# A change to a kernel

A Trainium2 kernel in raw Bass. Each change is traced through the code before it is run; then its result is given, and at the end why.

## The inputs

From the reference program:

~~~python
kernel_name = 'mk_seq_preln_d1_jaxref_r2_fc97ed'
_drawn_inputs = setup_inputs
def setup_inputs(seed: int=0):
    np.random.seed(seed)
    _w = jnp.asarray
    def _L0_attn_setup():
        import jax, jax.numpy as jnp
        import numpy as np
        EPS = 1e-08
        def unit_projection(x):
            f = jnp.fft.fft(x)
            f = f / (jnp.abs(f) + EPS)
            return jnp.fft.ifft(f).real
        def bind(a, b):
            return jnp.fft.ifft(jnp.fft.fft(a) * jnp.fft.fft(b)).real
        def unbind(s, a):
            return jnp.fft.ifft(jnp.fft.fft(s) * jnp.conj(jnp.fft.fft(a))).real
        key = jax.random.key(seed)
        B, S, D = (4, 2048, 512)
        ks = jax.random.split(key, 7)
        scale = 1.0 / np.sqrt(D)
        x = jax.random.normal(ks[0], (B, S, D), dtype=jnp.float32)
        Wq = jax.random.uniform(ks[1], (D, D), jnp.float32, -scale, scale)
        bq = jax.random.uniform(ks[2], (D,), jnp.float32, -scale, scale)
        Wk = jax.random.uniform(ks[3], (D, D), jnp.float32, -scale, scale)
        bk = jax.random.uniform(ks[4], (D,), jnp.float32, -scale, scale)
        Wv = jax.random.uniform(ks[5], (D, D), jnp.float32, -scale, scale)
        bv = jax.random.uniform(ks[6], (D,), jnp.float32, -scale, scale)
        return {'x': x, 'Wq': Wq, 'bq': bq, 'Wk': Wk, 'bk': bk, 'Wv': Wv, 'bv': bv}
    _L0_attn_in = _L0_attn_setup()
    def _L0_ffn_setup():
        import jax, jax.numpy as jnp
        import numpy as np
        DIM = 512
        DEPTH = 7
        PAR = 8
        N_NODES = 2 ** (DEPTH + 1) - 1
        WIDTH = PAR * N_NODES
        key = jax.random.key(seed)
        k1, k2, k3, k4 = jax.random.split(key, 4)
        init_k = float(np.sqrt(1.0 / DIM))
        init_k2 = float(np.sqrt(1.0 / ((DEPTH + 1) * PAR)))
        oldx = jax.random.normal(k1, (4, 1024, DIM), dtype=jnp.float32)
        W_in = jax.random.uniform(k2, (WIDTH, DIM), jnp.float32, -init_k, init_k)
        b_in = jax.random.uniform(k3, (WIDTH,), jnp.float32, -init_k, init_k)
        W_out = jax.random.uniform(k4, (DIM, WIDTH), jnp.float32, -init_k2, init_k2)
        return {'oldx': oldx, 'W_in': W_in, 'b_in': b_in, 'W_out': W_out}
    _L0_ffn_in = _L0_ffn_setup()
    _d = {'L0_attn_x': _L0_attn_in['x'], 'L0_attn_Wq': _L0_attn_in['Wq'], 'L0_attn_bq': _L0_attn_in['bq'], 'L0_attn_Wk': _L0_attn_in['Wk'], 'L0_attn_bk': _L0_attn_in['bk'], 'L0_attn_Wv': _L0_attn_in['Wv'], 'L0_attn_bv': _L0_attn_in['bv'], 'L0_ffn_W_in': _L0_ffn_in['W_in'], 'L0_ffn_b_in': _L0_ffn_in['b_in'], 'L0_ffn_W_out': _L0_ffn_in['W_out']}
    _x0 = _d['L0_attn_x']
    _d['L0_attn_x'] = jax.random.normal(jax.random.fold_in(jax.random.key(seed), 1), (2, 4096, 512), dtype=_x0.dtype)
    del _x0
    return _d
def setup_inputs(seed=0):
    import zlib
    import numpy as np
    out = dict(_drawn_inputs(seed))
    spreads = {}
    factors = {'L0_ffn_b_in': 5.354}
    for name, (base, spread) in spreads.items():
        noise = np.random.default_rng([zlib.crc32(name.encode()), seed]).standard_normal(out[name].shape)
        drawn = base * np.exp(spread * noise) if base else spread * noise
        out[name] = jnp.asarray(drawn.astype(out[name].dtype))
    for name, factor in factors.items():
        out[name] = (out[name] * factor).astype(out[name].dtype)
    return out
~~~

## The kernel

This version passes the check below. Parts that the changes do not touch are left out, as marked.

~~~python
from contextlib import ExitStack
import concourse.bass as bass
from concourse import mybir
P = 128
D = 512
KT = D // P
SEQ = 4096
TOK = 8192
T = 256
J = T // P
NB = TOK // T
SEQ_BLOCKS = SEQ // T
TREES = 8
NODES = 255
INNER = 127
GATHERED = (0, 1, 2)
LEAVES = len(GATHERED)
# ... lines 18 to 25 left out
ROW, ROW_BIAS, ROW_OUT = 1028, 512, 516
HB = D // 2
QI = D // 4 - 1
INSIDE = [*range(1, QI + 1, 2), *range(2, QI + 1, 2)]
# ... lines 30 to 36 left out
COS_EVEN, COS_ODD = slice(0, QI + 2), slice(QI + 2, 2 * QI + 3)
SIN_ODD, SIN_EVEN = slice(2 * QI + 3, 3 * QI + 4), slice(3 * QI + 4, D)
# ... lines 39 to 41 left out
F16 = mybir.dt.float16
# ... lines 43 to 45 left out
AX_X = mybir.AxisListType.X
RMAX = bass.bass_isa.ReduceOp.max
X_SCALE = 2.0 ** 11
LN_EPS = 1e-5
UNIT_EPS = 1e-8
ROOT_DOWN = 2.0 ** -28
# ... lines 52 to 59 left out
K, V, Q, G_IN, G_OUT = range(5)
GROUPS = 5
PIECES = 4
# ... lines 63 to 65 left out
def build(nc, x, wk, wv, wq, b_kvq, w_in_t, b_in_t, w_out_t, dft, eye, table_hi, table_lo, running_d,
          path_d, flags, keep_d, leaf_rows, leaf_ids, out):
    with ExitStack() as ctx:
        def sb(name, shape, dt=F32):
            return ctx.enter_context(nc.sbuf_tensor(name, shape, dt))
        def sem(name):
            return ctx.enter_context(nc.semaphore(name))
# ... lines 73 to 94 left out
        ln_eps = sb("ln_eps", [P, 1])
        root_warm = sb("root_warm", [P, 1])
        s_logit = sb("s_logit", [P, 1])
        s_act = sb("s_act", [P, 1])
        s_out = sb("s_out", [P, 1])
# ... lines 100 to 103 left out
        on_leaf = sb("on_leaf", [P, LEAVES, T], F16)
        leaf_row = sb("leaf_row", [P, LEAVES, J], U32)
        leaf_dot = sb("leaf_dot", [P, LEAVES, J])
        leaf_act = sb("leaf_act", [P, LEAVES, J])
# ... lines 108 to 115 left out
        def take(words):
            spot[0] += words
            return arena[:, spot[0] - words:spot[0]]
        raw = take(3 * 4 * T).rearrange("p (x c t) -> p x c t", x=3, c=4)
        sq = take(4 * T).rearrange("p (c t) -> p c t", c=4)
        mag = take(3 * 2 * T).rearrange("p (x c t) -> p x c t", x=3, c=2)
        prod = take(8 * T).rearrange("p (m c t) -> p m c t", m=4, c=2)
        cum = take(4 * T).rearrange("p (c t) -> p c t", c=4)
# ... lines 124 to 143 stand in the diff
        sp_hat = sb("sp_hat", [P, J, 3])
# ... lines 145 to 150 left out
        mv1 = sb("mv1", [P, J, 2])
        rs1 = sb("rs1", [P, J])
        st2 = sb("st2", [P, J, 6])
        mv2 = sb("mv2", [P, J, 2])
        rs2 = sb("rs2", [P, J])
# ... lines 156 to 167 left out
        fb_s = sb("fb_s", [P, KT, 3])
# ... lines 169 to 177 stand in the diff
        proj_in = [sem(f"proj_in{q}") for q in range(3)]
        win_in = sem("win_in")
# ... lines 180 to 198 left out
        consts_done = sem("consts_done")
# ... lines 200 to 203 left out
        wout_hi_done = sem("wout_hi_done")
        wout_lo_done = sem("wout_lo_done")
        x_loaded = sem("x_loaded")
        xr_ready = sem("xr_ready")
        ln1_stat = sem("ln1_stat")
        ln1_mv = sem("ln1_mv")
        ln1_std = sem("ln1_std")
        ln1_rstd = sem("ln1_rstd")
        ln1_shift = sem("ln1_shift")
        ln1_done = sem("ln1_done")
        xn1_hi_ready = sem("xn1_hi_ready")
        xn1_lo_ready = sem("xn1_lo_ready")
        xt_ready = sem("xt_ready")
# ... lines 217 to 236 left out
        bound = sem("bound")
# ... lines 238 to 245 left out
        idft_full = sem("idft_full")
        odd_ready = sem("odd_ready")
        folded = sem("folded")
        x1_unfolded = sem("x1_unfolded")
        x1_ready = sem("x1_ready")
        ln2_stat = sem("ln2_stat")
        ln2_mv = sem("ln2_mv")
        ln2_std = sem("ln2_std")
        ln2_rstd = sem("ln2_rstd")
# ... lines 255 to 260 stand in the diff
        act_ready = sem("act_ready")
# ... lines 262 to 264 left out
        leaf_row_ready = sem("leaf_row_ready")
        leaf_fetched = [sem(f"leaf_fetched{g}") for g in range(LEAVES)]
        leaf_dot_ready = sem("leaf_dot_ready")
        leaf_act_ready = sem("leaf_act_ready")
        leaf_added = sem("leaf_added")
        a_hi_ready = sem("a_hi_ready")
        a_lo_ready = sem("a_lo_ready")
        out_full = sem("out_full")
        y_ready = sem("y_ready")
# ... lines 274 to 289 left out
        def _(sp):
            w_out_v = w_out_t.rearrange("(m p) d -> p m d", p=P)
            def transpose(j, dst, done):
                sp.dma_start_transpose(out=dst[:, j].rearrange("p h k t -> p (h k) t"),
                                       in_=xn_pair[:, j].rearrange("p h d -> p (h d)")).then_inc(done, 16)
# ... lines 295 to 302 left out
            def first():
# ... lines 304 to 321 left out
                for j in range(J):
# ... lines 323 to 336 stand in the diff
                    sp.wait_ge(x_loaded, loaded)
                    sp.dma_start(xr, xa).then_inc(xr_ready, 16)
                if nxt:
                    sp.wait_ge(consts_done, 1)
# ... lines 341 to 364 stand in the diff
        @block.tensor
        def _(pe):
            def bias_fold():
                pe.wait_ge(dft_in, 16 * 2)
                pe.wait_ge(b_pair_ready, 1)
                for f in range(KT):
# ... lines 371 to 376 left out
                    mm = pe.matmul(bank_p[0][:, 6 * f:6 * f + 6], part[:, 1], pairs[1], start=False, stop=True)
# ... lines 378 to 385 left out
            def fold_tile(q, m):
                g = q * KT + m
                bank, d = fold_bank[g % FOLD_RING], slice(m * P, (m + 1) * P)
                if g >= FOLD_RING:
                    pe.wait_ge(wf_lo_done, g - FOLD_RING + 1)
                if m == 0:
                    pe.wait_ge(even_ready, q + 1)
                pe.matmul(bank[:, 0:EVEN_COLS], w_even[:, q, 0, d], dft_s[:, 0, 0:EVEN_COLS], start=True, stop=False)
                if m == 0:
                    pe.wait_ge(odd_rows_ready[q], 1)
                pe.matmul(bank[:, P:2 * P], w_odd[0:1, q, 1, d], ones[0:1, :], start=False, stop=False)
                pe.matmul(bank[:, 0:EVEN_COLS], w_even[:, q, 1, d], dft_s[:, 1, 0:EVEN_COLS], start=False, stop=True)
                pe.matmul(bank[:, EVEN_COLS:], w_odd[:, q, 0, d], dft_s[:, 0, EVEN_COLS:], start=True, stop=False)
                pe.matmul(bank[:, EVEN_COLS:], w_odd[:, q, 1, d], dft_s[:, 1, EVEN_COLS:], start=False,
                          stop=True).then_inc(fold_full, 1)
            def peaks_in_row(g):
                pe.wait_ge(peak_ready, 2 * (g - G_IN) + 1)
                pe.matmul(bank_l[3][0:1, 0:P], mxp[:, g:g + 1], ident[:, :], start=True, stop=True).then_inc(bound_full, 1)
            def peak_to_all(g):
                pe.wait_ge(peak_ready, 2 * (g - G_IN) + 2)
                pe.matmul(bank_l[3][:, 0:1], ones[0:1, :], top[0:1, g:g + 1], start=True, stop=True).then_inc(bound_full, 1)
# ... lines 407 to 432 left out
            def logits(i, t, c):
                if c == 0 and t == 0:
                    pe.wait_ge(x2t_ready, 16 * J * (i + 1))
                    if isinstance(i, int) and i == 0:
                        pe.wait_ge(win_hi_done, PIECES)
                        pe.wait_ge(win_lo_done, PIECES)
                        pe.wait_ge(grp_all, GROUPS)
                if c == 0 and t >= 4:
                    pe.wait_ge(a_lo_ready, TREES * i + t - 3)
                elif c == 0 and (not isinstance(i, int) or i):
# ... lines 443 to 449 stand in the diff
                        mm = pe.matmul(bank_l[t % 4][:, c * T:(c + 1) * T], a[:, k, w:w + P], x2t[:, :, b, k, :],
                                       start=(c == 0 and k == 0 and m == 0),
                                       stop=((t, c + 1) not in COLUMN and k == KT - 1 and m == 2))
                if (t, c + 1) not in COLUMN:
                    mm.then_inc(logit_full, 1)
            def counts(i, t):
                pe.wait_ge(dec_ready, TREES * i + t + 1)
                for c in range(2):
                    mm = pe.matmul(bank_l[t % 4][:, c * T:(c + 1) * T], path[:, c * P:(c + 1) * P],
                                   dec[:, t % HELD, :], start=False, stop=(c == 1), skip_group_check=True)
# ... lines 460 to 467 stand in the diff
            def nyquist_sums(n):
                pe.wait_ge(sp_kv_ready, n + 1)
                pe.matmul(sp_sums[:, 0:3], upper, sp_kv[:, 0:3], start=True, stop=False)
                pe.matmul(sp_sums[:, 0:3], full, sp_kv[:, 2:5], start=False, stop=True).then_inc(sp_sums_full, 1)
            def leaf_rows_of(i, rnd):
                if rnd:
                    pe.wait_ge(leaf_row_ready, len(ROUNDS) * i + rnd)
# ... lines 475 to 490 stand in the diff
                        pe.wait_ge(a_lo_ready, TREES * i + t + 1)
                    for m in [COLUMN[t, c] for c in range(2) if (t, c) in COLUMN]:
                        for a, w in ((a_hi, wout_hi), (a_hi, wout_lo), (a_lo, wout_hi)):
# ... lines 494 to 508 stand in the diff
                for c, cols in ((0, COS_EVEN), (1, COS_ODD), (2, SIN_EVEN), (3, SIN_ODD)):
                    pairs = [(z_hi[:, c, tok], tab_hi[:, cols]), (z_hi[:, c, tok], tab_lo[:, cols]),
                             (z_lo[:, c, tok], tab_hi[:, cols])]
                    last = products(bank_i[j][:, cols], pairs, None)
                last.then_inc(idft_full, 1)
# ... lines 514 to 516 left out
            def first():
# ... lines 518 to 526 left out
                fold_tile(K, 3)
                for m in range(KT):
                    fold_tile(V, m)
                bound_of(Q)
# ... lines 531 to 549 stand in the diff
                for j in range(J):
                    inverse_transform(j)
            def step(i, attn, nxt):
                n = i + 1
# ... lines 554 to 562 stand in the diff
                if attn:
# ... lines 564 to 580 left out
                counts(i, 5)
# ... lines 582 to 591 stand in the diff
            def std(n, mv, rs, have, done):
                act.wait_ge(have, J * (n + 1))
                act.activation(rs[:, :], mv[:, :, 1], ACT.Sqrt, bias=ln_eps[:, 0:1],
                               scale=X_SCALE ** -2).then_inc(done, 1)
            def shifted(n):
                act.wait_ge(ln1_shift, n - 1)
                act.wait_ge(xn1_lo_ready, J * n)
# ... lines 599 to 601 left out
            def nyquist_size(n):
                act.wait_ge(sp_rows_full, n + 1)
                act.activation(sp_size, sp_rows, ACT.Abs).then_inc(sp_abs_ready, 1)
            def z_high(n):
                act.wait_ge(z_sum, n + 1)
                act.activation(z_hi[:, 0:2, :], prod[:, 0], ACT.Copy).then_inc(z_hi_ready, 1)
                act.activation(z_hi[:, 2:4, :], prod[:, 2], ACT.Copy).then_inc(z_hi_ready, 1)
            def high(n, xn, normalised, done):
# ... lines 610 to 615 stand in the diff
                    ins = act.activation(raw[:, q, c, :], bank_p[0][:, c * T:(c + 1) * T], ACT.Identity,
                                         bias=bias_f[:, c, q:q + 1])
                ins.then_inc(raw_re, 1)
            def evac_im(n, q):
                act.wait_ge(proj_full, 6 * n + 2 * q + 2)
                if q == 0 and (not isinstance(n, int) or n):
                    act.wait_ge(sp_rows_full, n)
                act.activation(sp_raw[32 * q:32 * q + 1, :], bank_p[1][0:1, 0:T], ACT.Identity,
                               bias=bias_f[0:1, 2, q:q + 1])
                act.activation(raw[:, q, 2, :], bank_p[1][:, 0:T], ACT.Identity,
                               bias=bias_im0[:, q:q + 1], scale=flag[:, 0:1])
                act.activation(raw[:, q, 3, :], bank_p[1][:, T:2 * T], ACT.Identity,
                               bias=bias_f[:, 3, q:q + 1]).then_inc(raw_im, 1)
            def square(n, q):
                act.wait_ge(raw_re, 3 * n + q + 1)
                act.wait_ge(raw_im, 3 * n + q + 1)
                if q or not isinstance(n, int) or n:
                    act.wait_ge(ss_ready, 3 * n + q)
                act.activation(sq, raw[:, q], ACT.Square, scale=ROOT_DOWN).then_inc(sq_ready, 1)
            def root(n, q):
                act.wait_ge(ss_ready, 3 * n + q + 1)
                act.activation(mag[:, q], mag[:, q], ACT.Sqrt).then_inc(root_ready, 1)
# ... lines 638 to 643 left out
            def leaf_row_copy(i, rnd):
                act.wait_ge(leaf_row_full, len(ROUNDS) * i + rnd + 1)
                if not isinstance(i, int) or i:
                    for g in ROUNDS[rnd]:
# ... lines 648 to 654 stand in the diff
                    act.wait_ge(leaf_added, LEAVES * (i - 1) + g + 1)
                for j in range(J):
                    ins = act.activation(leaf_act[:, g, j:j + 1], leaf_dot[:, g, j:j + 1], ACT.Silu,
                                         bias=fetched[:, g, j, ROW_BIAS:ROW_BIAS + 1], scale=1.0 / X_SCALE)
                ins.then_inc(leaf_act_ready, 1)
            def silu(i, t):
                act.wait_ge(count_full, TREES * i + t + 1)
                for c in [c for c in range(2) if (t, c) in COLUMN]:
                    ins = act.activation(bank_l[t % 4][:, c * T:(c + 1) * T], bank_l[t % 4][:, c * T:(c + 1) * T],
# ... lines 664 to 680 left out
            def win_high(c):
                if c == 0:
                    act.wait_ge(proj_full, 1)
                weight_high(chunks(win_s)[c], chunks(win_hi.rearrange("p k w -> p (k w)"))[c], G_IN,
                            win_hi_done)
            def wout_high(c):
                if c == 0:
                    act.wait_ge(win_hi_done, PIECES)
                    act.wait_ge(win_lo_done, PIECES)
                weight_high(chunks(wout_s)[c], chunks(wout_hi.rearrange("p m d -> p (m d)"))[c], G_OUT,
                            wout_hi_done)
# ... lines 692 to 704 left out
            def first():
# ... lines 706 to 734 left out
                std(1, mv1, rs1, ln1_mv, ln1_std)
# ... lines 736 to 798 stand in the diff
                silu(i, 0)
# ... lines 800 to 807 left out
                leaf(i, 2)
# ... lines 809 to 816 stand in the diff
                    shifted(n + 1)
                    act.wait_ge(x2t_ready, 16 * J * (i + 1))
                    high(n + 1, xn1, ln1_done, xn1_hi_ready)
# ... lines 820 to 822 left out
                act_high(i, 5)
# ... lines 824 to 833 stand in the diff
            pool.memset(ones[:, :], 1.0).then_inc(cleared, 1)
            pool.memset(one[:, :], 1.0)
            pool.memset(ln_eps[:, :], LN_EPS * X_SCALE ** -2).then_inc(cleared, 1)
# ... lines 837 to 893 left out
            def held(value):
                return value if isinstance(value, int) else pool.snap(pool.to_reg(value))
# ... lines 896 to 926 left out
        def _(dve):
            def stats(n, src, st, mv, stat, done):
                for j in range(J):
                    ins = dve.bn_stats(st[:, j, :], src[:, j, :])
                ins.then_inc(stat, 1)
                if not isinstance(n, int):
                    dve.wait_ge(consts_done, 1)
                dve.wait_ge(stat, n + 1)
                for j in range(J):
                    dve.bn_aggr(mv[:, j, :], st[:, j, :]).then_inc(done, 1)
            def normalise(n, src, dst, mv, rs, std, rstd, done):
                dve.wait_ge(std, n + 1)
                dve.reciprocal(rs[:, :], rs[:, :]).then_inc(rstd, 1)
                dve.wait_ge(rstd, n + 1)
                for j in range(J):
                    dve.tensor_scalar(dst[:, j, :], src[:, j, :], mv[:, j, 0:1], rs[:, j:j + 1], ALU.subtract,
                                      ALU.mult).then_inc(done, 1)
            def next_stats(n):
                dve.wait_ge(x_loaded, 16 * (n + 1))
                stats(n, xa, st1, mv1, ln1_stat, ln1_mv)
# ... lines 947 to 952 left out
            def low_of(n, j, xn, have, done):
                dve.wait_ge(have, J * n + j + 1)
                dve.tensor_tensor(xn_pair[:, j, 1, :], xn[:, j, :], xn_pair[:, j, 0, :],
                                  ALU.subtract).then_inc(done, 1)
# ... lines 957 to 962 stand in the diff
            def kv_denominator(n):
                dve.wait_ge(den_ready, 2 * n + 1)
                dve.wait_ge(root_ready, 3 * n + V + 1)
                dve.scalar_tensor_tensor(out=mag[:, V], in0=mag[:, V], scalar=eps_s[:, V:V + 1], in1=mag[:, K],
# ... lines 967 to 970 left out
            def k_scale(n):
                dve.wait_ge(kv_rinv_ready, 2 * n + 2)
                for part in (slice(0, 2), slice(2, 4)):
                    ins = dve.scalar_tensor_tensor(out=raw[:, K, part], in0=raw[:, K, part], scalar=ROOT_DOWN,
# ... lines 975 to 995 left out
            def nyquist_carry(n):
                dve.wait_ge(sp_z_ready, n + 1)
                dve.tensor_scalar(sp_carry[:, :], sp_sums[:, J:J + 1], sp_carry[:, 0:1], keep[:, bass.ds(n + 1, 1)],
                                  ALU.add, ALU.mult).then_inc(sp_carry_ready, 1)
# ... lines 1000 to 1022 left out
            def act_low(i, t):
                dve.wait_ge(a_hi_ready, TREES * i + t + 1)
                wide = 1 if t in GATHERED else 2
                m = slice(COLUMN[t, 0], COLUMN[t, 0] + wide)
                dve.scalar_tensor_tensor(out=a_lo[:, m, :],
                                         in0=bank_l[t % 4][:, 0:wide * T].rearrange("p (c t) -> p c t", c=wide),
                                         scalar=s_act[:, 0:1], in1=a_hi[:, m, :], op0=ALU.mult,
# ... lines 1030 to 1049 stand in the diff
                bank = bank_i[j]
# ... lines 1051 to 1057 stand in the diff
                for part, sign in ((odds, ALU.subtract), (evens, ALU.add)):
                    up, down = cos[:, part], cos[:, QI + part.start:QI + part.stop]
                    dve.scalar_tensor_tensor(out=up, in0=ce[:, part], scalar=top, in1=co[:, part], op0=sign, op1=ALU.add)
                    dve.scalar_tensor_tensor(out=down, in0=ce[:, part], scalar=top, in1=co[:, part], op0=sign,
# ... lines 1062 to 1071 left out
                dve.tensor_tensor(xj[:, 2 * QI:edge], cos, sin, ALU.subtract).then_inc(x1_unfolded, 1)
                dve.wait_ge(x1_unfolded, J * i + j + 1)
                dve.scalar_tensor_tensor(out=xj, in0=xj, scalar=IDFT_SCALE, in1=xr[:, j, :], op0=ALU.mult,
                                         op1=ALU.add).then_inc(x1_ready, 1)
# ... lines 1076 to 1082 stand in the diff
                dve.tensor_tensor(w_even[:, q], wnat_s[:, q, 0:2], wnat_s[:, q, 2:4], ALU.add).then_inc(even_ready, 1)
            def peak_of(g, n):
                dve.tensor_reduce(mxp[:, g:g + 1], mx[:, g, 0:n], AX_X, ALU.max).then_inc(peak_ready, 1)
            def peak_row(g):
                dve.wait_ge(bound_full, 3 + 2 * (g - G_IN) + 1)
                dve.tensor_reduce(top[0:1, g:g + 1], bank_l[3][0:1, 0:P], AX_X, ALU.max).then_inc(peak_ready, 1)
# ... lines 1089 to 1110 left out
            def fold_low(g):
                q, m = g // KT, g % KT
                weight_low(fold_bank[g % FOLD_RING][:, :], wf_hi[:, q, m, :], wf_lo[:, q, m, :], q, wf_hi_done, g + 1,
                           wf_lo_done)
            def win_low(c):
                weight_low(chunks(win_s)[c], chunks(win_hi.rearrange("p k w -> p (k w)"))[c],
                           chunks(win_lo.rearrange("p k w -> p (k w)"))[c], G_IN, win_hi_done, c + 1, win_lo_done)
            def wout_low(c):
                weight_low(chunks(wout_s)[c], chunks(wout_hi.rearrange("p m d -> p (m d)"))[c],
                           chunks(wout_lo.rearrange("p m d -> p (m d)"))[c], G_OUT, wout_hi_done, c + 1,
                           wout_lo_done)
# ... lines 1122 to 1167 left out
            def first():
# ... lines 1169 to 1203 left out
                fold_low(7)
                dve.wait_ge(win_in, 16 * 3)
                dve.tensor_reduce(mx[:, G_IN, PIECES:PIECES + 1], bias_in[:, :, :].rearrange("p c t -> p (c t)"), AX_X,
                                  ALU.max, apply_absolute_value=True).then_inc(bias_peak_ready, 1)
# ... lines 1208 to 1245 stand in the diff
                scale_group(G_OUT)
# ... lines 1247 to 1267 stand in the diff
                decide(i, 0)
                if attn:
# ... lines 1270 to 1282 stand in the diff
                act_low(i, 1)
                if attn:
                    nyquist_inverse(n)
                    q_inverse(n, 0)
# ... lines 1287 to 1306 left out
                if attn:
                    carries(n)
                act_low(i, 6)
# ... lines 1310 to 1321 stand in the diff
def constants():
# ... lines 1323 to 1329 left out
    inside, even, odd = INSIDE, k[:P], k[P:]
# ... lines 1331 to 1408 left out
~~~

## The check

Each version is built for the chip and then run in the instruction-level simulator with its race detector on. The run must end, and the outputs must be finite and agree with the reference within bounds. A version can fail by a data race, a semaphore race, a deadlock, NaN or inf, wrong values, a read of memory that it has not written, or a refusal by the build. The simulator fills memory that was never written with NaN and refuses most reads of bytes that still belong to an earlier tile.

## Change 1, to the kernel above

~~~diff
--- before.py
+++ after.py
@@ -124,20 +124,21 @@
         z_hi = take(2 * T).bitcast(F16).rearrange("p (c t) -> p c t", c=4)
         z_lo = take(2 * T).bitcast(F16).rearrange("p (c t) -> p c t", c=4)
         x1 = take(J * D).rearrange("p (j d) -> p j d", j=J)
-        xn2 = take(J * D).rearrange("p (j d) -> p j d", j=J)
+        kept = take(J * D).rearrange("p (j d) -> p j d", j=J)
         abs_s = arena[:, spot[0] - 2 * J * D:spot[0]]
         xa = take(J * D).rearrange("p (j d) -> p j d", j=J)
         xr = take(J * D).rearrange("p (j d) -> p j d", j=J)
         xn1 = take(J * D).rearrange("p (j d) -> p j d", j=J)
         xt = take(4 * T).bitcast(F16).rearrange("p (j h k t) -> p j h k t", j=J, h=2, k=KT)
         ffn_spot = spot[0]
-        x2t = take(4 * T).bitcast(F16).rearrange("p (j h k t) -> p j h k t", j=J, h=2, k=KT)
         a_hi = take(DENSE * T // 2).bitcast(F16).rearrange("p (m t) -> p m t", m=DENSE)
         a_lo = take(DENSE * T // 2).bitcast(F16).rearrange("p (m t) -> p m t", m=DENSE)
         fetched = take(LEAVES * J * ROW).rearrange("p (g j w) -> p g j w", g=LEAVES, j=J)
+        x2t = take(4 * T).bitcast(F16).rearrange("p (j h k t) -> p j h k t", j=J, h=2, k=KT)
         y = fetched[:, LEAVES - 1, :, 0:D]
         xn_pair = sb("xn_pair", [P, J, 2, D], F16)
         odd = sb("odd", [P, J, 2 * QI + 2])
+        fold = sb("fold", [P, 4 * QI])
         dec = sb("dec", [P, HELD, T], BF16)
         sp_raw = sb("sp_raw", [96, T])
         sp_den = sb("sp_den", [P, J, 3])
@@ -169,9 +170,11 @@
         bank_p = [ctx.enter_context(nc.psum_tensor(f"bank_p{n}", [P, D], F32)) for n in range(2)]
         bank_l = [ctx.enter_context(nc.psum_tensor(f"bank_l{n}", [P, D], F32)) for n in range(4)]
         bank_i = [ctx.enter_context(nc.psum_tensor(f"bank_i{n}", [P, D], F32)) for n in range(J)]
-        sp_rows = bank_i[1][:, 0:3 * J].rearrange("p (j q) -> p j q", q=3)
-        sp_sums = bank_i[1][:, 8:8 + J + 1]
-        sp_size = bank_i[1][:, 16:16 + 3 * J].rearrange("p (j q) -> p j q", q=3)
+        xn2 = [bank_i[j][:, :] for j in range(J)]
+        total = [bank_l[2 + j][:, :] for j in range(J)]
+        sp_rows = bank_p[1][:, 0:3 * J].rearrange("p (j q) -> p j q", q=3)
+        sp_sums = bank_p[1][:, 8:8 + J + 1]
+        sp_size = bank_p[1][:, 16:16 + 3 * J].rearrange("p (j q) -> p j q", q=3)
         fold_bank = [*bank_l[0:3], *bank_i]
         const_in = sem("const_in")
         dft_in = sem("dft_in")
@@ -255,6 +258,8 @@
         ln2_done = sem("ln2_done")
         xn2_hi_ready = sem("xn2_hi_ready")
         xn2_lo_ready = sem("xn2_lo_ready")
+        xn2_kept = sem("xn2_kept")
+        total_begun = sem("total_begun")
         x2t_ready = sem("x2t_ready")
         logit_full = sem("logit_full")
         dec_ready = sem("dec_ready")
@@ -323,14 +328,19 @@
                     sp.wait_ge(proj_full, 6)
                     sp.wait_ge(xn1_lo_ready, J + j + 1)
                     transpose(j, xt, xt_ready)
+                for j in range(J):
+                    sp.wait_ge(xn2_lo_ready, j + 1)
+                    transpose(j, x2t, x2t_ready)
             def held(value):
                 return value if isinstance(value, int) else sp.snap(sp.to_reg(value))
             def step(i, attn, nxt):
                 n = i + 1
                 normalised, copied, loaded = held(J * (n + 1)), held(16 * (n + 1)), held(16 * (n + 1))
-                residual, first, second = held(J * i + J), held(J * i + 1), held(J * i + 2)
-                projected, classified = held(6 * n + 6), held(TREES * i)
+                residual = held(J * i + J)
+                projected, classified = held(6 * n + 6), held(TREES * (i + 1))
                 split1 = [held(J * (n + 1) + j + 1) for j in range(J)]
+                split2 = [held(J * n + j + 1) for j in range(J)]
+                results = [held(J * i + j + 1) for j in range(J)]
                 if attn:
                     sp.wait_ge(consts_done, 1)
                     sp.wait_ge(x1_ready, residual)
@@ -341,24 +351,20 @@
                     sp.wait_ge(ln1_done, normalised)
                     sp.wait_ge(xr_ready, copied)
                     sp.dma_start(xa, x_v[n + 1]).then_inc(x_loaded, 16)
-                for j, have in enumerate((first, second)):
-                    sp.wait_ge(consts_done, 1)
-                    if not isinstance(i, int) or i:
-                        sp.wait_ge(logit_full, classified)
-                    sp.wait_ge(xn2_lo_ready, have)
-                    if isinstance(i, int) and i == 0:
-                        sp.wait_ge(wout_hi_done, 1)
-                        sp.wait_ge(wout_lo_done, 1)
-                    transpose(j, x2t, x2t_ready)
-                if nxt:
                     for j in range(J):
                         sp.wait_ge(consts_done, 1)
                         sp.wait_ge(proj_full, projected)
                         sp.wait_ge(xn1_lo_ready, split1[j])
                         transpose(j, xt, xt_ready)
-                for j, have in enumerate((first, second)):
+                if attn:
+                    for j in range(J):
+                        sp.wait_ge(consts_done, 1)
+                        sp.wait_ge(logit_full, classified)
+                        sp.wait_ge(xn2_lo_ready, split2[j])
+                        transpose(j, x2t, x2t_ready)
+                for j in range(J):
                     sp.wait_ge(consts_done, 1)
-                    sp.wait_ge(y_ready, have)
+                    sp.wait_ge(y_ready, results[j])
                     sp.dma_start(out_v[i][:, j, :], y[:, j, :]).then_inc(y_stored, 16)
             steps(sp, first, step)
             sp.wait_ge(y_stored, 16 * J * NB)
@@ -443,7 +449,7 @@
                     if t < J:
                         pe.wait_ge(y_ready, J * (i - 1) + t + 1)
                     else:
-                        pe.wait_ge(a_lo_ready, TREES * (i - 1) + 5 + t)
+                        pe.wait_ge(leaf_added, LEAVES * i)
                 w = COLUMN[t, c] * P
                 for k in range(KT):
                     for m, (a, b) in enumerate(((win_hi, 0), (win_hi, 1), (win_lo, 0))):
@@ -460,8 +466,6 @@
                 mm.then_inc(count_full, 1)
             def nyquist_rows(n):
                 pe.wait_ge(raw_im, 3 * n + 3)
-                if not isinstance(n, int) or n:
-                    pe.wait_ge(x1_ready, J * n)
                 for j in range(J):
                     mm = pe.matmul(sp_rows[:, j, :], sp_raw[:, j * P:(j + 1) * P], row_of, start=True, stop=True)
                 mm.then_inc(sp_rows_full, 1)
@@ -475,16 +479,17 @@
                 for g in ROUNDS[rnd]:
                     pe.wait_ge(leaf_ready, LEAVES * i + g + 1)
                     for j in range(J):
-                        mm = pe.matmul(bank_i[0][:, J * g + j:J * g + j + 1], on_leaf[:, g, j * P:(j + 1) * P],
+                        mm = pe.matmul(bank_p[0][:, J * g + j:J * g + j + 1], on_leaf[:, g, j * P:(j + 1) * P],
                                        leaf_id[:, g:g + 1], start=True, stop=True)
                 mm.then_inc(leaf_row_full, 1)
-            def down(i, j):
+            def down(i, j, trees):
                 tok = slice(j * P, (j + 1) * P)
-                if isinstance(i, int) and i == 0:
+                if isinstance(i, int) and i == 0 and trees[0] == 0:
                     pe.wait_ge(wout_hi_done, PIECES)
                     pe.wait_ge(wout_lo_done, PIECES)
-                pe.wait_ge(a_lo_ready, TREES * i + 5 + j)
-                for t in range(TREES):
+                if trees[0] == 0:
+                    pe.wait_ge(a_lo_ready, TREES * i + 5 + j)
+                for t in trees:
                     if j == 0:
                         if t == 3:
                             counts(i, TREES - 1)
@@ -494,15 +499,17 @@
                             mm = pe.matmul(bank_l[j][:, :], a[:, m, tok], w[:, m, :],
                                            start=(m == 0 and a is a_hi and w is wout_hi),
                                            stop=(m == DENSE - 1 and a is a_lo))
-                mm.then_inc(out_full, 1)
+                if trees[-1] == TREES - 1:
+                    mm.then_inc(out_full, 1)
             def transform_back(i):
                 n = i + 1
                 pe.wait_ge(z_hi_ready, 2 * n + 2)
                 pe.wait_ge(z_lo_ready, 2 * n + 2)
                 pe.wait_ge(leaf_row_ready, len(ROUNDS) * (i + 1))
                 pe.wait_ge(sp_carry_ready, n + 1)
-                for j in range(J):
-                    pe.wait_ge(x1_ready, J * i + j + 1)
+                pe.wait_ge(x2t_ready, 16 * J * (i + 1))
+                pe.wait_ge(xn2_kept, J * (i + 1))
+                for j in range(J):
                     inverse_transform(j)
             def inverse_transform(j):
                 tok = slice(j * P, (j + 1) * P)
@@ -531,19 +538,17 @@
                 pe.wait_ge(xt_ready, 16 * J)
                 project(0, K)
                 fold_tile(Q, 0)
+                fold_tile(Q, 1)
                 project(0, V)
-                pe.wait_ge(win_in, 16 * 3)
-                for m in range(1, KT):
-                    fold_tile(Q, m)
-                peaks_in_row(G_IN)
+                fold_tile(Q, 2)
+                fold_tile(Q, 3)
                 project(0, Q)
-                peak_to_all(G_IN)
                 pe.wait_ge(const_in, 16 * N_CONST)
                 nyquist_rows(0)
-            def first_back():
+                pe.wait_ge(win_in, 16 * 3)
+                peaks_in_row(G_IN)
+                peak_to_all(G_IN)
                 nyquist_sums(0)
-                peaks_in_row(G_OUT)
-                peak_to_all(G_OUT)
                 pe.wait_ge(z_hi_ready, 2)
                 pe.wait_ge(z_lo_ready, 2)
                 pe.wait_ge(sp_carry_ready, 1)
@@ -554,9 +559,11 @@
                 if attn:
                     project(n, K)
                     project(n, V)
+                if isinstance(i, int) and i == 0:
+                    peaks_in_row(G_OUT)
+                    peak_to_all(G_OUT)
+                if attn:
                     project(n, Q)
-                if isinstance(i, int) and i == 0:
-                    first_back()
                 logits(i, 0, 0)
                 logits(i, 1, 0)
                 counts(i, 0)
@@ -582,10 +589,11 @@
                 counts(i, 6)
                 if attn:
                     nyquist_sums(n)
-                down(i, 0)
-                down(i, 1)
+                down(i, 0, range(TREES))
+                down(i, 1, range(0, 6))
                 if attn:
                     transform_back(i)
+                down(i, 1, range(6, TREES))
             steps(pe, first, step)
         @block.scalar
         def _(act):
@@ -610,6 +618,27 @@
                 for j in range(J):
                     act.wait_ge(normalised, J * n + j + 1)
                     act.activation(xn_pair[:, j, 0, :], xn[:, j, :], ACT.Copy).then_inc(done, 1)
+            def high2(n):
+                for j in range(J):
+                    act.wait_ge(ln2_done, J * n + j + 1)
+                    act.activation(xn_pair[:, j, 0, :], xn2[j], ACT.Copy).then_inc(xn2_hi_ready, 1)
+            def keep_rows(n):
+                if not isinstance(n, int) or n:
+                    act.wait_ge(leaf_dot_ready, LEAVES * n)
+                for j in range(J):
+                    act.wait_ge(xn2_lo_ready, J * n + j + 1)
+                    act.activation(kept[:, j, :], xn2[j], ACT.Copy).then_inc(xn2_kept, 1)
+            def begin_total(i):
+                act.wait_ge(a_lo_ready, TREES * (i + 1))
+                for j in range(J):
+                    act.activation(total[j], x1[:, j, :], ACT.Copy).then_inc(total_begun, 1)
+            def odd_copies(n):
+                for j in range(J):
+                    if not isinstance(n, int) or n:
+                        act.wait_ge(x1_unfolded, J * n)
+                    act.wait_ge(idft_full, J * n + j + 1)
+                    act.activation(odd[:, j, :], bank_i[j][:, COS_ODD.start:SIN_ODD.stop],
+                                   ACT.Copy).then_inc(odd_ready, 1)
             def evac_re(n, q):
                 act.wait_ge(proj_full, 6 * n + 2 * q + 1)
                 for c in range(2):
@@ -648,7 +677,7 @@
                         act.wait_ge(leaf_fetched[g], 16 * J * i)
                 g, n = ROUNDS[rnd][0], len(ROUNDS[rnd])
                 act.activation(leaf_row[:, g:g + n, :].rearrange("p g j -> p (g j)"),
-                               bank_i[0][:, J * g:J * (g + n)], ACT.Copy).then_inc(leaf_row_ready, 1)
+                               bank_p[0][:, J * g:J * (g + n)], ACT.Copy).then_inc(leaf_row_ready, 1)
             def leaf_silu(i, g):
                 act.wait_ge(leaf_dot_ready, LEAVES * i + g + 1)
                 if not isinstance(i, int) or i:
@@ -736,63 +765,45 @@
                 evac_re(0, Q)
                 evac_im(0, Q)
                 square(0, Q)
+                root(0, Q)
                 nyquist_size(0)
-                act.wait_ge(xt_ready, 16 * J)
-                high(1, xn1, ln1_done, xn1_hi_ready)
-                root(0, Q)
                 win_high(0)
                 win_high(1)
-                win_high(2)
-                win_high(3)
                 for c in range(PIECES):
                     wout_rows(c)
-                act.wait_ge(bound, 1)
-                for q in (K, V):
-                    evac_re(1, q)
-                    evac_im(1, q)
                 act.wait_ge(z_sum, 1)
                 act.activation(z_hi[:, 0:2, :], prod[:, 0], ACT.Copy).then_inc(z_hi_ready, 1)
                 act.activation(z_hi[:, 2:4, :], prod[:, 2], ACT.Copy).then_inc(z_hi_ready, 1)
-                evac_re(1, Q)
-                evac_im(1, Q)
+                act.wait_ge(xt_ready, 16 * J)
+                high(1, xn1, ln1_done, xn1_hi_ready)
+                win_high(2)
+                win_high(3)
+                odd_copies(0)
+                std(0, mv2, rs2, ln2_mv, ln2_std)
+                act.wait_ge(xt_ready, 16 * J * 2)
+                high2(0)
+                keep_rows(0)
             def step(i, attn, nxt):
                 n = i + 1
-                for j in range(J):
-                    if not isinstance(i, int) or i:
-                        act.wait_ge(x1_unfolded, J * i)
-                    act.wait_ge(idft_full, J * i + j + 1)
-                    act.activation(odd[:, j, :], bank_i[j][:, COS_ODD.start:SIN_ODD.stop],
-                                   ACT.Copy).then_inc(odd_ready, 1)
-                act.activation(root_warm[:, :], ln_eps[:, :], ACT.Sqrt)
-                begun = isinstance(i, int) and i == 0
-                if attn and not begun:
+                if attn:
                     evac_re(n, K)
                     evac_im(n, K)
-                if attn and not begun:
+                    square(n, K)
                     evac_re(n, V)
-                if attn:
-                    square(n, K)
-                std(i, mv2, rs2, ln2_mv, ln2_std)
-                if attn and not begun:
                     evac_im(n, V)
-                if attn:
-                    act.wait_ge(xt_ready, 16 * J * (n + 1))
-                high(i, xn2, ln2_done, xn2_hi_ready)
+                    root(n, K)
+                    square(n, V)
+                    evac_re(n, Q)
+                    root(n, V)
+                    evac_im(n, Q)
+                    square(n, Q)
+                if nxt:
+                    std(n + 1, mv1, rs1, ln1_mv, ln1_std)
+                if attn:
+                    root(n, Q)
                 if isinstance(i, int) and i == 0:
                     for c in range(PIECES):
                         wout_high(c)
-                if attn:
-                    square(n, V)
-                    root(n, K)
-                if attn and not begun:
-                    evac_re(n, Q)
-                if attn:
-                    root(n, V)
-                if attn and not begun:
-                    evac_im(n, Q)
-                if attn:
-                    square(n, Q)
-                    root(n, Q)
                 if isinstance(i, int) and i == 0:
                     act.wait_ge(ffn_consts_done, 1)
                     act.wait_ge(wout_lo_done, PIECES)
@@ -809,8 +820,6 @@
                 act_high(i, 2)
                 leaf_row_copy(i, 0)
                 silu(i, 3)
-                if nxt:
-                    std(n + 1, mv1, rs1, ln1_mv, ln1_std)
                 act_high(i, 3)
                 silu(i, 4)
                 if nxt:
@@ -824,10 +833,19 @@
                 act_high(i, 6)
                 silu(i, 7)
                 act_high(i, 7)
+                begin_total(i)
                 if attn:
                     z_high(n)
                 for g in range(LEAVES):
                     leaf_silu(i, g)
+                if attn:
+                    odd_copies(n)
+                    std(n, mv2, rs2, ln2_mv, ln2_std)
+                if nxt:
+                    act.wait_ge(xt_ready, 16 * J * (n + 2))
+                if attn:
+                    high2(n)
+                    keep_rows(n)
             steps(act, first, step)
         @block.gpsimd
         def _(pool):
@@ -957,6 +975,27 @@
             def low(n, xn, have, done):
                 for j in range(J):
                     low_of(n, j, xn, have, done)
+            def normalise2(n):
+                dve.wait_ge(ln2_std, n + 1)
+                dve.reciprocal(rs2[:, :], rs2[:, :]).then_inc(ln2_rstd, 1)
+                dve.wait_ge(ln2_rstd, n + 1)
+                for j in range(J):
+                    dve.tensor_scalar(xn2[j], x1[:, j, :], mv2[:, j, 0:1], rs2[:, j:j + 1], ALU.subtract,
+                                      ALU.mult).then_inc(ln2_done, 1)
+            def low2(n):
+                for j in range(J):
+                    dve.wait_ge(xn2_hi_ready, J * n + j + 1)
+                    dve.tensor_tensor(xn_pair[:, j, 1, :], xn2[j], xn_pair[:, j, 0, :],
+                                      ALU.subtract).then_inc(xn2_lo_ready, 1)
+            def residual_stats(n):
+                if not isinstance(n, int) or n:
+                    dve.wait_ge(total_begun, J * n)
+                for j in range(J):
+                    dve.wait_ge(idft_full, J * n + j + 1)
+                    dve.wait_ge(xr_ready, 16 * (n + 1))
+                    residual(n, j)
+                dve.wait_ge(x1_ready, J * n + J)
+                stats(n, x1, st2, mv2, ln2_stat, ln2_mv)
             def q_inverse(n, h):
                 dve.wait_ge(den_ready, 2 * n + 2)
                 dve.reciprocal(mag[:, Q, h], mag[:, Q, h]).then_inc(rinv_ready, 1)
@@ -1030,20 +1069,24 @@
                                          op1=ALU.subtract).then_inc(a_lo_ready, 1)
             def leaf_dots(i, g):
                 dve.wait_ge(leaf_fetched[g], 16 * J * (i + 1))
+                dve.wait_ge(xn2_kept, J * (i + 1))
                 if not isinstance(i, int) or i:
                     dve.wait_ge(leaf_act_ready, LEAVES * (i - 1) + g + 1)
                 for j in range(J):
                     row = fetched[:, g, j, 0:D]
-                    ins = dve.scalar_tensor_tensor(out=row, in0=row, scalar=1.0, in1=xn2[:, j, :], op0=ALU.mult,
+                    ins = dve.scalar_tensor_tensor(out=row, in0=row, scalar=1.0, in1=kept[:, j, :], op0=ALU.mult,
                                                    op1=ALU.mult, accum_out=leaf_dot[:, g, j:j + 1])
                 ins.then_inc(leaf_dot_ready, 1)
             def leaf_add(i, g):
                 dve.wait_ge(leaf_act_ready, LEAVES * i + g + 1)
                 if g:
                     dve.wait_ge(leaf_added, LEAVES * i + g)
-                for j in range(J):
-                    ins = dve.scalar_tensor_tensor(out=x1[:, j, :], in0=fetched[:, g, j, ROW_OUT:ROW_OUT + D],
-                                                   scalar=leaf_act[:, g, j:j + 1], in1=x1[:, j, :], op0=ALU.mult,
+                else:
+                    dve.wait_ge(total_begun, J * (i + 1))
+                for j in range(J):
+                    to = y[:, j, :] if g == LEAVES - 1 else total[j]
+                    ins = dve.scalar_tensor_tensor(out=to, in0=fetched[:, g, j, ROW_OUT:ROW_OUT + D],
+                                                   scalar=leaf_act[:, g, j:j + 1], in1=total[j], op0=ALU.mult,
                                                    op1=ALU.add)
                 ins.then_inc(leaf_added, 1)
             def residual(i, j):
@@ -1051,7 +1094,7 @@
                 ce, co = bank[:, COS_EVEN], odd[:, j, 0:QI + 1]
                 so, se = odd[:, j, QI + 1:2 * QI + 2], bank[:, SIN_EVEN]
                 dve.wait_ge(odd_ready, J * i + j + 1)
-                cos, sin = xn2[:, j, 0:2 * QI], xn2[:, j, 2 * QI:4 * QI]
+                cos, sin = fold[:, 0:2 * QI], fold[:, 2 * QI:4 * QI]
                 xj, edge = x1[:, j, :], 4 * QI
                 dve.wait_ge(sp_z_ready, i + 1)
                 top, odds, evens = sp_z[:, j:j + 1], slice(0, ODDS), slice(ODDS, QI)
@@ -1076,7 +1119,7 @@
             def result(i, j):
                 dve.wait_ge(out_full, J * i + j + 1)
                 dve.wait_ge(leaf_added, LEAVES * (i + 1))
-                dve.scalar_tensor_tensor(out=y[:, j, :], in0=bank_l[j][:, :], scalar=s_out[:, 0:1], in1=x1[:, j, :],
+                dve.scalar_tensor_tensor(out=y[:, j, :], in0=bank_l[j][:, :], scalar=s_out[:, 0:1], in1=y[:, j, :],
                                          op0=ALU.mult, op1=ALU.add).then_inc(y_ready, 1)
             def even_rows(q):
                 dve.wait_ge(proj_in[q], 16)
@@ -1208,38 +1251,41 @@
                 dve.wait_ge(x_loaded, 16 * 2)
                 stats(1, xa, st1, mv1, ln1_stat, ln1_mv)
                 fold_low(2 * KT)
+                fold_low(2 * KT + 1)
                 kv_denominator(0)
                 kv_inverse(0, 0)
                 kv_inverse(0, 1)
-                fold_low(2 * KT + 1)
+                fold_low(2 * KT + 2)
+                fold_low(2 * KT + 3)
                 k_scale(0)
-                fold_low(2 * KT + 2)
                 first_bind()
-                fold_low(2 * KT + 3)
                 running_sum(0)
+                q_inverse(0, 0)
+                q_inverse(0, 1)
                 dve.wait_ge(bias_peak_ready, 1)
                 dve.wait_ge(rows_summed, 3 + PIECES)
                 peak_of(G_IN, PIECES + 1)
                 peak_row(G_IN)
-                normalise(1, xa, xn1, mv1, rs1, ln1_std, ln1_rstd, ln1_done)
                 scale_group(G_IN)
-                low(1, xn1, xn1_hi_ready, xn1_lo_ready)
-                q_inverse(0, 0)
-                q_inverse(0, 1)
                 nyquist_den(0)
-                win_low(0)
                 nyquist_inverse(0)
                 nyquist_unit(0)
                 nyquist_bind(0)
+                win_low(0)
+                win_low(1)
                 first_unbind()
+                normalise(1, xa, xn1, mv1, rs1, ln1_std, ln1_rstd, ln1_done)
                 dve.wait_ge(const_in, 16 * N_CONST)
                 carries(0)
                 nyquist_unbind(0)
                 nyquist_carry(0)
                 first_z_low()
-                win_low(1)
+                low(1, xn1, xn1_hi_ready, xn1_lo_ready)
                 win_low(2)
                 win_low(3)
+                residual_stats(0)
+                normalise2(0)
+                low2(0)
                 dve.wait_ge(rows_summed, 3 + 2 * PIECES)
                 peak_of(G_OUT, PIECES)
                 peak_row(G_OUT)
@@ -1247,21 +1293,8 @@
                 feed_forward_constants()
             def step(i, attn, nxt):
                 n = i + 1
-                if not isinstance(i, int) or i:
-                    dve.wait_ge(y_ready, J * i)
-                    dve.wait_ge(xn2_lo_ready, J * i)
-                    dve.wait_ge(leaf_dot_ready, LEAVES * i)
-                for j in range(J):
-                    dve.wait_ge(idft_full, J * i + j + 1)
-                    dve.wait_ge(xr_ready, 16 * (i + 1))
-                    residual(i, j)
-                dve.wait_ge(x1_ready, J * i + J)
-                stats(i, x1, st2, mv2, ln2_stat, ln2_mv)
-                normalise(i, x1, xn2, mv2, rs2, ln2_std, ln2_rstd, ln2_done)
-                low(i, xn2, xn2_hi_ready, xn2_lo_ready)
-                if isinstance(i, int) and i == 0:
-                    wout_low(0)
-                    wout_low(1)
+                if nxt:
+                    next_stats(n + 1)
                 if attn:
                     kv_denominator(n)
                     kv_inverse(n, 0)
@@ -1270,13 +1303,11 @@
                     kv_inverse(n, 1)
                     k_scale(n)
                 if isinstance(i, int) and i == 0:
-                    wout_low(2)
-                    wout_low(3)
+                    for c in range(PIECES):
+                        wout_low(c)
                 decide(i, 1)
                 decide(i, 2)
                 act_low(i, 0)
-                if nxt:
-                    next_stats(n + 1)
                 if attn:
                     nyquist_den(n)
                 decide(i, 3)
@@ -1310,12 +1341,15 @@
                 act_low(i, 7)
                 if attn:
                     nyquist_unbind(n)
+                    nyquist_carry(n)
                 for g in range(LEAVES):
                     leaf_dots(i, g)
-                if attn:
-                    nyquist_carry(n)
                 for g in range(LEAVES):
                     leaf_add(i, g)
+                if attn:
+                    residual_stats(n)
+                    normalise2(n)
+                    low2(n)
                 result(i, 0)
                 result(i, 1)
             steps(dve, first, step)
~~~

### Trace

1. Hunks in order.
 - Arena: `xn2` becomes `kept`; `x2t` moves behind `fetched`; new `fold` of 4*127*4 = 2032 bytes.
 - PSUM: `xn2` = `bank_i`, `total` = `bank_l[2]`, `bank_l[3]`; `sp_rows`, `sp_sums`, `sp_size` move to `bank_p[1]`.
 - Semaphores `xn2_kept` and `total_begun` are new.
 - SP: `x2t` of block 0 is transposed in `first`, of block n in step i.
 - PE: logits t=2,3 wait on `leaf_added`; leaf rows go to `bank_p[0]`; `down` is split; `transform_back` waits on `x2t_ready` and `xn2_kept`; `first` is reordered.
 - ACT: `high2`, `keep_rows`, `begin_total`, `odd_copies`; new orders.
 - DVE: `normalise2`, `low2`, `residual_stats`; leaf adds go to `total`, then `y`; new orders.

2. Does `x2t` in `first` land on staged weights? The old step 0 waited only for chunk 0 of `wout_hi_done`/`wout_lo_done` before writing the 1024 words at `ffn_spot`, so `wout_s` appears to start there. With GATHERED = 3, 13 dense columns give 13*512 = 6656 words. The new `x2t` starts at 1664+1664+6168 = 9496, beyond it. The staging declarations are left out; the printed lines show no overlap.

3. Operand legality. `normalise2` reads SBUF and writes fp32 PSUM. `low2` has `xn2[j]` as its only PSUM input, and `leaf_add` only `total[j]`. `result` reads `bank_l[j]` in PSUM and `y` in SBUF. The PSUM page of the Trainium skill allows one PSUM tensor input and 4-byte writes, so all are legal. For g=2, `leaf_add` writes words 0:512 of a fetched row and reads 516:1028, which are disjoint.

4. `bank_i` lifetime. Block n: PE fills it, ACT copies the odd part, DVE folds it, then `normalise2` overwrites it. Could `normalise2` meet an ACT read? `residual` waits `odd_ready` J*i+j+1 for each j, and `residual_stats` waits `x1_ready`. Next, `high2` reads after `ln2_done`, `low2` after `xn2_hi_ready` J*n+j+1, and `keep_rows` after `xn2_lo_ready` J*n+j+1. ACT and DVE therefore never hold one bank together. PE refills it in `transform_back(i)` after `x2t_ready` 32(i+1) and `xn2_kept` 2(i+1): for i=0, 32 and 2, both produced in `first`; for i=7, 256 and 16. All three readers are covered.

5. `bank_p` sharing. Can `project(n+1, K)` overwrite Nyquist sums still being read? It follows `transform_back(i)`, which waits `sp_carry_ready` n+1. `nyquist_carry(n)` is the last printed DVE reader, after `nyquist_unbind(n)`. In `first` PE waits `sp_carry_ready` 1. For `bank_p[0]`, `transform_back` waits `leaf_row_ready` len(ROUNDS)*(i+1). In the other direction, `nyquist_rows` waits `raw_im` 3n+3, so Q's evacuation is finished. `leaf_rows_of` waits `leaf_ready`; ACT's `leaf(i, 2)` stands after `evac_re(n, Q)` on its queue, which suggests that ACT feeds that semaphore. The incrementing line is left out; printed order leaves nothing open.

6. `total`. `begin_total(i)` waits `a_lo_ready` 8(i+1), so trees 6 and 7 have released both banks. `leaf_add(i, 0)` waits `total_begun` 2(i+1), and later g chain on `leaf_added`. In step 1 logits t=2,3 wait `leaf_added` 3, which includes the last read by g=2; t=0,1 wait `y_ready` 1 and 2. `peaks_in_row(G_OUT)` uses `bank_l[3]` in step 0, but `logits` waits `grp_all` 5 first. Ordered.

7. `x1` and `fold`. The removed waits on `y_ready`, `xn2_lo_ready` and `leaf_dot_ready` protected `x1` and the old `xn2`. `result` now reads `y`; the ACT reader of `x1` is `begin_total`, and `residual_stats(n)` waits `total_begun` J*n before writing (n=1: 2). `fold` is shared by both j: could j=1 overwrite it early? `residual(0)` waits `x1_unfolded` J*i+1, incremented by the instruction that reads `cos` and `sin` last, before j=1 starts. `kept` is rewritten only after `leaf_dot_ready` 3n, and read after `xn2_kept` 2(i+1).

8. `xn_pair` alternates: xn1 of n+1, then xn2 of n. In `first`, `high2(0)` waits `xt_ready` 64, both blocks' transposes. In step i, `high(n+1)` waits `x2t_ready` 32(i+1), and `high2(n)` waits `xt_ready` 32(n+2) when `nxt`. In the last attention step there is no xn1 in between, and ACT has passed logits that needed `x2t_ready`. SP waits `logit_full` 8(i+1) before overwriting `x2t`. All closed.

9. The removed `act.wait_ge(bound, 1)`: may `evac_re(1, K)` overwrite `raw` still in use? ACT has already passed `z_sum` 1, downstream of bind and unbind. In the loop, `z_high(n)` precedes the next evacuation. The old protection survives in another form.

10. Deadlock in `first`. DVE reaches `peak_row(G_IN)`, needing PE `peaks_in_row(G_IN)`, which follows `nyquist_rows(0)`, which needs `raw_im` 3 from ACT. ACT needs `root(0, Q)` before `nyquist_size`; `q_inverse` then finds its denominator through Pool, whose order is left out but unchanged. ACT does `win_high` 0 and 1 before `z_sum`, and DVE needs exactly `win_low` 0 and 1 before `first_unbind`. Then `normalise(1)` feeds `high(1)`, `low(1)` feeds `xt`, ACT issues `win_high` 2 and 3 before `odd_copies`, and DVE issues `win_low` 2 and 3 before `residual_stats(0)`. No cycle.
 Step 0: PE projects K and V, then G_OUT peaks. DVE's `peak_row(G_OUT)` follows `low2(0)`, and ACT evacuates K after `keep_rows(0)`, which also needs only `low2(0)`. `std(2)` waits on `next_stats(2)`, first in DVE's step; SP's load waits `x1_ready` 2 and `ln1_done` 4, both done. No cycle.

11. Deadlock at step end. DVE waits in `residual_stats(n)` for `idft_full`. PE issues `transform_back` before the rest of `down(i, 1)`, needing `sp_carry_ready` (now before `leaf_dots`) and `z_hi_ready` (before `leaf_silu`). ACT's `high2` needs `xt` of n+1, which SP issues before `x2t`. SP stores `y` last, and `result` follows `low2`. The split `down` keeps its start flag on m=0 and its stop on m=12; `bank_i` is another bank, so the open sum survives.

12. Values: `x1` plus leaves 0, 1, 2, then the scaled bank, in the same order as before. The riskiest access is `normalise2` writing over `bank_i` with the inverse transform refilling it; `x2t_ready` and `xn2_kept` in `transform_back` close it. The remaining doubt lies in Pool's order and the staging aliases, which are left out. The forecast is a pass.

Verdict before the run: it passes the check (chance of passing: 78 in 100).

### Result

The version passed the check.

## Why change 1 passed

A near version deadlocked:

~~~text
DeadlockException: Deadlock detected!
simulate(): machine quiescent with 21 timeline(s) still parked — deadlock:
  core 0 I-2454: parked on SemWait { wait: SyncWait { sync_type: semaphore, id: 157, ant_name: Some("sp_rows_full"), wait_mode: sem_ge_imm, wait_value: Some(1), wait_reg: None }, receive_overhead_ns: 8 }
  core 0 I-3100: parked on SemWait { wait: SyncWait { sync_type: semaphore, id: 150, ant_name: Some("root_ready"), wait_mode: sem_ge_imm, wait_value: Some(3), wait_reg: None }, receive_overhead_ns: 35 }
[cut]
~~~

From that version to this one (the hunks that bear on the fault; 8 others are left out):

~~~diff
--- before.py
+++ after.py
@@ -546,9 +544,9 @@
                 fold_tile(Q, 3)
                 project(0, Q)
+                pe.wait_ge(const_in, 16 * N_CONST)
+                nyquist_rows(0)
                 pe.wait_ge(win_in, 16 * 3)
                 peaks_in_row(G_IN)
                 peak_to_all(G_IN)
-                pe.wait_ge(const_in, 16 * N_CONST)
-                nyquist_rows(0)
                 nyquist_sums(0)
                 pe.wait_ge(z_hi_ready, 2)
@@ -767,12 +766,8 @@
                 evac_im(0, Q)
                 square(0, Q)
+                root(0, Q)
                 nyquist_size(0)
-                act.wait_ge(xt_ready, 16 * J)
-                high(1, xn1, ln1_done, xn1_hi_ready)
-                root(0, Q)
                 win_high(0)
                 win_high(1)
-                win_high(2)
-                win_high(3)
                 for c in range(PIECES):
                     wout_rows(c)
@@ -780,10 +775,12 @@
                 act.activation(z_hi[:, 0:2, :], prod[:, 0], ACT.Copy).then_inc(z_hi_ready, 1)
                 act.activation(z_hi[:, 2:4, :], prod[:, 2], ACT.Copy).then_inc(z_hi_ready, 1)
+                act.wait_ge(xt_ready, 16 * J)
+                high(1, xn1, ln1_done, xn1_hi_ready)
+                win_high(2)
+                win_high(3)
                 odd_copies(0)
                 std(0, mv2, rs2, ln2_mv, ln2_std)
                 act.wait_ge(xt_ready, 16 * J * 2)
                 high2(0)
-                for c in range(PIECES):
-                    wout_high(c)
                 keep_rows(0)
             def step(i, attn, nxt):
~~~

The near version broke in `first`, and `root(0, Q)` ahead of `nyquist_size(0)` on ACT keeps it right.

The near version's message prints two parked waits: `sp_rows_full` at 1, which is the wait in `nyquist_size(0)`, and `root_ready` at 3, the count that `root(0, Q)` supplies. There ACT stood in `nyquist_size(0)` with `root(0, Q)` behind it. PE had `nyquist_rows(0)` behind `peaks_in_row(G_IN)`, which needs `peak_ready`. In the order printed for the passing version, DVE reaches `peak_of(G_IN, PIECES + 1)` only after `q_inverse(0, 0)`, which waits for `den_ready` 2. Likely the waiter on `root_ready` 3 produces that count; its lines are left out. The circle is then closed.

The passing version cuts it twice: `root(0, Q)` moves up, and `nyquist_rows(0)` comes before `peaks_in_row(G_IN)`. The PE move alone would not do (not run): the near version's `high(1, xn1, ln1_done, xn1_hi_ready)` also stood before `root(0, Q)`, while DVE's `normalise(1, ...)` comes after `q_inverse`. Here `high(1, ...)` follows the z copies.

The rule comes from the code and the message: a queue's later instruction cannot meet a wait that holds an earlier one. Elsewhere the refill of `bank_i` is held by `x2t_ready` and `xn2_kept` in `transform_back`.

On a chip. No chip run of this version is shown, and a pass in the simulator leaves that open.

The trace in hindsight. The forecast was right. Step 10 decided it: it put `root(0, Q)` before `nyquist_size` and `nyquist_rows(0)` before `peaks_in_row(G_IN)`, the two orders the near version lacked. The recounted values hold: `xt_ready` 64 for `high2(0)`, 256 and 16 at i=7, offset 9496 for `x2t`.

Step 10 rested on Pool's unprinted order, step 2 on the unprinted start of `wout_s`, step 5 on the unprinted increment of `leaf_ready`, and step 9 on the unprinted producer of `z_sum`. The pass settles these doubts for the simulated run only.

To carry over. When start-up work is reordered on several in-order queues, follow each wait to its producer and list what stands ahead of that producer on its own queue; here one square root behind a wait closed a circle through PE and DVE.
